# A change to a kernel

A Trainium2 kernel in Tile. Each change is traced through the code before it is run; then its result is given, and at the end why.

## The inputs

The reference program's inputs, by name, type and shape:

~~~text
L0_attn_x: float32 [16, 512, 128]
L0_attn_Wq: float32 [128, 128]
L0_attn_Wk: float32 [128, 32]
L0_attn_Wv: float32 [128, 32]
L0_attn_Wo: float32 [128, 128]
L0_ffn_Win: float32 [128, 64]
L0_ffn_bin_: float32 [64]
L0_ffn_W1: float32 [64, 16]
L0_ffn_b1: float32 [64, 16]
L0_ffn_W2: float32 [64, 16]
L0_ffn_b2: float32 [64]
L0_ffn_Wout: float32 [64, 128]
L0_ffn_bout: float32 [128]
L1_attn_W_toP: float32 [128, 64]
L1_attn_W_U: float32 [128, 64, 4]
L1_attn_W_F: float32 [128, 64]
L1_attn_W_V: float32 [64, 4]
L1_attn_W_lam: float32 [64, 64]
L1_attn_B_mat: float32 [64, 64]
L1_attn_C_mat: float32 [64, 64]
L1_attn_W_fromP: float32 [64, 128]
L1_ffn_gate_w: float32 [8, 128]
L1_ffn_w1: float32 [8, 128, 512]
L1_ffn_w2: float32 [8, 512, 128]
~~~

## The kernel

This version passes the check below. Parts that the changes do not touch are left out, as marked.

~~~python
from contextlib import ExitStack
import concourse.bass as bass
import concourse.tile as tile
from concourse import mybir
from concourse.masks import make_causal_mask, make_identity
from concourse._compat import with_exitstack
F32 = mybir.dt.float32
U32 = mybir.dt.uint32
BF16 = mybir.dt.bfloat16
AF = mybir.ActivationFunctionType
ALU = mybir.AluOpType
AX = mybir.AxisListType
P = 128
S = 512
NT = S // P
D = 128
M = 64
HALF = 8
# ... lines 19 to 24 stand in the diff
CAP = 128
EPS = 1e-5
NEG = -1.0e30
@with_exitstack
def tile_macaron(
    ctx: ExitStack,
    tc: tile.TileContext,
    x_in, wq_in, wk_in, wv_in, wo_in,
    win_in, bin_in, kw1_in, kb1_in, kw2_in, kb2_in, wout_in, bout_in,
    wtop_in, wu_in, wf_in, wvv_in, wlam_in, bmat_in, cmat_in, wfrom_in,
    gate_in, mw1_in, mw2_in,
    rope_in, rows_in,
    out,
):
    nc = tc.nc
    B = x_in.shape[0]
    PSUM = bass.MemoryType.PSUM
    const = ctx.enter_context(tc.tile_pool(name="const", bufs=1))
    x = []
    for b in range(B):
        xt = const.tile([P, NT, D], F32, name=f"x{b}")
        nc.sync.dma_start(out=xt, in_=x_in[b].rearrange("(c p) d -> p c d", p=P))
        x.append(xt)
    xnd = [tc.dram_tile([S, D], F32, name=f"xnd{b}") for b in range(B)]
    ident = const.tile([P, P], F32, name="ident")
    make_identity(nc, ident)
    mhalf = const.tile([P, NT], F32, name="mhalf")
    nc.gpsimd.memset(mhalf, -0.5)
# ... lines 53 to 60 stand in the diff
    tokI = const.tile([CAP, B * E], U32, name="tokI")
    gainT = const.tile([CAP, B * E], F32, name="gainT")
    def layernorm(small, xt, dst):
        st = small.tile([P, NT, 6], F32, name="ln_st")
        mv = small.tile([P, NT, 2], F32, name="ln_mv")
        for c in range(NT):
            nc.vector.bn_stats(out=st[:, c, :], in_=xt[:, c, :])
        for c in range(NT):
            nc.vector.bn_aggr(out=mv[:, c, :], in_=st[:, c, :])
        ve = small.tile([P, NT], F32, name="ln_ve")
        nc.vector.tensor_scalar_add(ve, mv[:, :, 1], EPS)
        rstd = small.tile([P, NT], F32, name="ln_rstd")
        nc.gpsimd.tensor_tensor(rstd, ve, mhalf, ALU.pow)
        for c in range(NT):
            nc.vector.tensor_scalar(
                dst[:, c, :], xt[:, c, :], mv[:, c, 0:1], rstd[:, c : c + 1],
                ALU.subtract, ALU.mult,
            )
    def transposed(psum, tag, src, dst, copy):
        ps = psum.tile([P, NT, P], F32, name="ps_t", tag=tag)
        for c in range(NT):
            nc.tensor.transpose(ps[:, c, :], src[:, c, :], ident)
        copy(dst, ps.rearrange("p c q -> p (c q)"))
    def gate_scores(psum, tag, xnT, b):
        ps = psum.tile([P, NT, E], F32, name="ps_g", tag=tag)
        for c in range(NT):
            nc.tensor.matmul(ps[:, c, :], lhsT=xnT[:, bass.ts(c, P)], rhs=gateT, start=True, stop=True)
        nc.vector.tensor_copy(scores[:, :, b, :], ps)
    with ExitStack() as ph:
# ... lines 90 to 96 stand in the diff
        win = cst.tile([D, 2, M], F32, name="win")
        binc = cst.tile([P, 1], F32, name="binc")
        kw1 = cst.tile([P, HALF], F32, name="kw1")
        kb1 = cst.tile([P, HALF], F32, name="kb1")
        kw2 = cst.tile([P, HALF], F32, name="kw2")
        for a in range(2):
            rows = slice(a * M, (a + 1) * M)
            cols = slice(a * HALF, (a + 1) * HALF)
            nc.scalar.dma_start(out=win[:, a, :], in_=win_in)
            nc.scalar.dma_start(out=binc[rows, :], in_=bin_in.unsqueeze(1))
            nc.scalar.dma_start(out=kw1[rows, :], in_=kw1_in[:, cols])
            nc.scalar.dma_start(out=kb1[rows, :], in_=kb1_in[:, cols])
# ... lines 109 to 320 stand in the diff
            gp = ph.enter_context(tc.tile_pool(name="moe_g", bufs=3))
            wp = ph.enter_context(tc.tile_pool(name="moe_w", bufs=2))
            hp = ph.enter_context(tc.tile_pool(name="moe_h", bufs=3))
            mm = ph.enter_context(tc.tile_pool(name="moe_mm", bufs=2, space=PSUM))
            php = ph.enter_context(tc.tile_pool(name="moe_ph", bufs=2, space=PSUM))
            pyp = ph.enter_context(tc.tile_pool(name="moe_py", bufs=2, space=PSUM))
            pacc = ph.enter_context(tc.tile_pool(name="moe_acc", bufs=2, space=PSUM))
            iota = cst.tile([P, S], F32, name="iota")
            nc.gpsimd.iota(iota, pattern=[[1, S]], base=0, channel_multiplier=0,
                           allow_small_or_imprecise_dtypes=True)
            mx = cst.tile([P, NT * B], F32, name="mx")
            sc3 = scores.rearrange("p c b e -> p (c b) e")
            pr3 = probs.rearrange("p c (b e) -> p (c b) e", e=E)
            nc.vector.tensor_reduce(mx, sc3, AX.X, ALU.max)
            nc.vector.tensor_sub(pr3, sc3, mx.unsqueeze(2).to_broadcast([P, NT * B, E]))
            nc.scalar.activation(pr3, pr3, AF.Exp)
            sm = cst.tile([P, NT * B], F32, name="sm")
            nc.vector.tensor_reduce(sm, pr3, AX.X, ALU.add)
            rs = cst.tile([P, NT * B], F32, name="rs")
            nc.vector.reciprocal(rs, sm)
            nc.vector.tensor_mul(pr3, pr3, rs.unsqueeze(2).to_broadcast([P, NT * B, E]))
            wk = cst.tile([P, S], F32, name="wk")
            transposed(mm, "mm", probs, wk, nc.vector.tensor_copy)
            gain = cst.tile([P, CAP], F32, name="gain")
            tok = cst.tile([P, CAP], U32, name="tok")
            for i in range(CAP // 8):
                m8 = gain[:, bass.ts(i, 8)]
                nc.vector.max(out=m8, in_=wk)
                nc.vector.max_index(tok[:, bass.ts(i, 8)], m8, wk)
                nc.vector.match_replace(out=wk, in_to_replace=m8, in_values=wk, imm_value=-1.0)
            tokf = cst.tile([P, CAP], F32, name="tokf")
            nc.vector.tensor_copy(tokf, tok)
            ps = mm.tile([P, 2, P], F32, name="ps_r", tag="mm")
            nc.tensor.transpose(ps[:, 0, :], tokf, ident)
            nc.tensor.transpose(ps[:, 1, :], gain, ident)
            nc.vector.tensor_copy(tokT, ps[:, 0, :])
            nc.vector.tensor_copy(tokI, ps[:, 0, :])
            nc.vector.tensor_scalar_mul(gainT, ps[:, 1, :], 0.5)
            def fetch(b):
                xg = gp.tile([CAP, E, D], F32, name="xg")
                for e in range(E):
                    n = b * E + e
                    nc.gpsimd.indirect_dma_start(
                        out=xg[:, e, :], out_offset=None, in_=xnd[b],
                        in_offset=bass.IndirectOffsetOnAxis(ap=tokI[:, n : n + 1], axis=0),
                    )
                return xg
            def dispatch(b, xg):
                xinT = wp.tile([D, E, CAP], F32, name="xinT")
                for half in range(2):
                    copy = nc.vector.tensor_copy if half else nc.scalar.copy
                    sl = slice(half * 4, half * 4 + 4)
                    transposed(mm, "mm", xg[:, sl, :], xinT[:, sl, :].rearrange("d e j -> d (e j)"), copy)
                return xinT
            def mlp(b, xinT):
                acc = pacc.tile([P, NT, D], F32, name="acc")
                hs, ys = {}, {}
                for step in range(E + 2):
                    if step < E:
                        e = step
                        pst = php.tile([P, NF, CAP], F32, name="ps_h")
                        for f in range(NF):
                            nc.tensor.matmul(pst[:, f, :], lhsT=mw1[:, e, bass.ts(f, P)],
                                             rhs=xinT[:, e, :], start=True, stop=True)
                        h = hp.tile([P, NF, CAP], F32, name="h")
                        nc.scalar.activation(h, pst, AF.Gelu)
                        hs[e] = h
                    if 1 <= step <= E:
                        e = step - 1
                        n = b * E + e
                        sel = hp.tile([CAP, S], F32, name="sel")
                        nc.vector.tensor_scalar(sel, iota, tokT[:, n : n + 1], None, ALU.is_equal)
                        h = hs.pop(e)
                        py = pyp.tile([CAP, D], F32, name="ps_y")
                        for f in range(NF):
                            nc.tensor.matmul(py, lhsT=h[:, f, :], rhs=mw2[:, e, f, :],
                                             start=(f == 0), stop=(f == NF - 1))
                        ye = hp.tile([CAP, D], F32, name="ye")
                        nc.vector.tensor_scalar_mul(ye, py, gainT[:, n : n + 1])
                        ys[e] = ye, sel
                    if step >= 2:
                        e = step - 2
                        ye, sel = ys.pop(e)
                        for c in range(NT):
                            nc.tensor.matmul(acc[:, c, :], lhsT=sel[:, bass.ts(c, P)], rhs=ye,
                                             start=(e == 0 and c == 0), stop=(e == E - 1),
                                             skip_group_check=True)
# ... lines 408 to 411 left out
            ready = dispatch(0, xgs.pop(0))
            for b in range(B):
                now = ready
                if b + 2 < B:
                    xgs.append(fetch(b + 2))
                if b + 1 < B:
                    ready = dispatch(b + 1, xgs.pop(0))
                mlp(b, now)
    experts(last=False)
    with ExitStack() as ph:
        cst = ph.enter_context(tc.tile_pool(name="ssm_const", bufs=1))
        small = ph.enter_context(tc.tile_pool(name="ssm_small", bufs=4))
        wp = ph.enter_context(tc.tile_pool(name="ssm_w", bufs=3))
        mm = ph.enter_context(tc.tile_pool(name="ssm_mm", bufs=8, space=PSUM))
        wu = cst.tile([D, M, 4], F32, name="wu")
        nc.scalar.dma_start(out=wu, in_=wu_in)
        wvb = cst.tile([D, M, 4], F32, name="wvb")
        nc.sync.dma_start(out=wvb.rearrange("p m a -> p (m a)"),
                          in_=wvv_in.rearrange("m a -> (m a)").partition_broadcast(P))
        weff = cst.tile([D, M], F32, name="weff")
        nc.scalar.dma_start(out=weff, in_=wtop_in)
        wf = cst.tile([D, M], F32, name="wf")
        nc.scalar.dma_start(out=wf, in_=wf_in)
        blocks = []
        for name, src in (("wlam", wlam_in), ("bmat", bmat_in), ("cmat", cmat_in)):
            t = cst.tile([P, P], F32, name=name)
            nc.gpsimd.memset(t, 0.0)
            for a in range(2):
                nc.sync.dma_start(out=t[a * M : (a + 1) * M, a * M : (a + 1) * M], in_=src)
            blocks.append(t)
        wlam, bmat, cmat = blocks
        wfrom = cst.tile([P, D], F32, name="wfrom")
        for a in range(2):
            nc.scalar.dma_start(out=wfrom[a * M : (a + 1) * M, :], in_=wfrom_in)
        nc.vector.tensor_mul(wu, wu, wvb)
        ws = cst.tile([D, M], F32, name="ws")
        nc.vector.tensor_reduce(ws, wu, AX.X, ALU.add)
        nc.vector.tensor_add(weff, weff, ws)
        for pair in range(B // 2):
            pt = mm.tile([P, S], F32, name="ps_t2", tag="mm")
            pf = mm.tile([P, S], F32, name="ps_f", tag="mm")
            for a in range(2):
                b = 2 * pair + a
                xl = wp.tile([P, NT, D], F32, name="xl")
                layernorm(small, x[b], xl)
                xT = wp.tile([D, S], F32, name="xT")
                transposed(mm, "mm", xl, xT, nc.scalar.copy)
                rows = slice(a * M, (a + 1) * M)
                nc.tensor.matmul(pt[rows, :], lhsT=weff, rhs=xT, start=True, stop=True)
                nc.tensor.matmul(pf[rows, :], lhsT=wf, rhs=xT, start=True, stop=True)
            t = wp.tile([P, S], F32, name="t")
            nc.vector.tensor_copy(t, pt)
            fg = wp.tile([P, S], F32, name="fg")
            nc.scalar.activation(fg, pf, AF.Sigmoid)
            pl = mm.tile([P, S], F32, name="ps_l", tag="mm")
# ... lines 467 to 469 left out
            pu = mm.tile([P, S], F32, name="ps_u", tag="mm")
            nc.tensor.matmul(pu, lhsT=bmat, rhs=t, start=True, stop=True)
            s = wp.tile([P, S], F32, name="s")
            nc.vector.tensor_tensor_scan(s, lam, pu, 0.0, ALU.mult, ALU.add)
            pc = mm.tile([P, S], F32, name="ps_c2", tag="mm")
# ... lines 475 to 477 left out
            for a in range(2):
                b = 2 * pair + a
                rows = slice(a * M, (a + 1) * M)
                po = mm.tile([P, NT, D], F32, name="ps_h2", tag="mm")
                for c in range(NT):
                    nc.tensor.matmul(po[:, c, :], lhsT=tt[rows, bass.ts(c, P)], rhs=wfrom[rows, :],
                                     start=True, stop=True)
                nc.vector.tensor_add(x[b], po, x[b])
                xn = wp.tile([P, NT, D], F32, name="xl")
                layernorm(small, x[b], xn)
                nc.sync.dma_start(out=xnd[b].rearrange("(c p) d -> p c d", p=P), in_=xn)
                xT = wp.tile([D, S], F32, name="xT")
                transposed(mm, "mm", xn, xT, nc.scalar.copy)
                gate_scores(mm, "mm", xT, b)
# ... lines 492 to 501 left out
def _constants():
    import numpy as np
    f = np.float32
    half = HD // 2
# ... lines 506 to 508 left out
    d = np.arange(P) % HD
    rope = np.stack([cos[d % half], np.where((d < half)[:, None], -sin[d % half], sin[d % half])], axis=1)
    w = np.arange(P) % 32
    rows = np.stack(
        [w // 8 == g for g in range(NG)] + [w < 16, w == 16, w >= 16, w == 0], axis=1
    )
    return {"rope": np.ascontiguousarray(rope, dtype=f), "rows": np.ascontiguousarray(rows.astype(f))}
def kernel(**inputs):
# ... lines 517 to 519 left out
    from concourse import mybir as _mybir
    from concourse.bass_utils import run_bass_kernel_spmd as _run
# ... lines 522 to 525 left out
    for name, a in given.items():
        arrays[f"in_{name}_dram"] = a
        args.append(nc.dram_tensor(f"in_{name}_dram", a.shape, _mybir.dt.from_np(a.dtype), kind="ExternalInput").ap())
    for i, (shape, dtype) in enumerate(_OUTS):
        dt = _mybir.dt.from_np(_np.dtype(dtype))
        args.append(nc.dram_tensor(f"out_{i}_dram", shape, dt, kind="ExternalOutput").ap())
# ... lines 532 to 536 left out
~~~

## The check

Each version is built for the chip and then run in the instruction-level simulator with its race detector on. The run must end, and the outputs must be finite and agree with the reference within bounds. A version can fail by a data race, a semaphore race, a deadlock, NaN or inf, wrong values, a read of memory that it has not written, or a refusal by the build. The simulator fills memory that was never written with NaN and refuses most reads of bytes that still belong to an earlier tile. Tile gives a tile its slot at its first write; tiles of one tag take their slots in the order in which the code first writes them, while other ready work may be reordered; a deadlock over slots is found when the kernel is built.

## Change 1, to the kernel above

~~~diff
--- before.py
+++ after.py
@@ -19,6 +19,9 @@
 HD = 8
 NR = 4
 NG = 4
+NH = NR * NG
+NQP = 10
+MXR = 96
 E = 8
 F = 512
 NF = F // P
@@ -53,8 +56,6 @@
     gate_sb = const.tile([E, D], F32, name="gate_sb")
     nc.scalar.dma_start(out=gate_sb, in_=gate_in)
     gateT = const.tile([D, E], F32, name="gateT")
-    mw1 = const.tile([D, E, F], F32, name="mw1")
-    mw2 = const.tile([P, E, NF, D], F32, name="mw2")
     scores = const.tile([P, NT, B, E], F32, name="scores")
     probs = const.tile([P, NT, B * E], F32, name="probs")
     tokT = const.tile([CAP, B * E], F32, name="tokT")
@@ -90,7 +91,8 @@
         cst = ph.enter_context(tc.tile_pool(name="p1_const", bufs=1))
         small = ph.enter_context(tc.tile_pool(name="p1_small", bufs=4))
         w2p = ph.enter_context(tc.tile_pool(name="p1_w2", bufs=2))
-        hp = ph.enter_context(tc.tile_pool(name="p1_h", bufs=4))
+        w1p = ph.enter_context(tc.tile_pool(name="p1_w1", bufs=1))
+        hp = ph.enter_context(tc.tile_pool(name="p1_h", bufs=8))
         ptp = ph.enter_context(tc.tile_pool(name="p1_pt", bufs=2))
         mm = ph.enter_context(tc.tile_pool(name="p1_mm", bufs=2, space=PSUM))
         scp = ph.enter_context(tc.tile_pool(name="p1_sc", bufs=3, space=PSUM))
@@ -109,212 +111,308 @@
             nc.scalar.dma_start(out=kw2[rows, :], in_=kw2_in[:, cols])
         kb2 = cst.tile([M, 1], F32, name="kb2")
         nc.scalar.dma_start(out=kb2, in_=kb2_in.unsqueeze(1))
-        wout = cst.tile([M + 1, D], F32, name="wout")
-        nc.scalar.dma_start(out=wout[0:M, :], in_=wout_in)
-        nc.scalar.dma_start(out=wout[M : M + 1, :], in_=bout_in.unsqueeze(0))
+        wout = cst.tile([P, D], F32, name="wout")
+        for a in range(2):
+            nc.scalar.dma_start(out=wout[a * M : (a + 1) * M, :], in_=wout_in)
+        bout = cst.tile([1, D], F32, name="bout")
+        nc.scalar.dma_start(out=bout, in_=bout_in.unsqueeze(0))
         rbias = cst.tile([P, HALF], F32, name="rbias")
         nc.vector.scalar_tensor_tensor(rbias, in0=kw1, scalar=binc, in1=kb1, op0=ALU.mult, op1=ALU.add)
-        diag = cst.tile([P, HALF, M], F32, name="diag")
-        for a in range(2):
-            rows = slice(a * M, (a + 1) * M)
-            for u in range(HALF):
-                nc.vector.tensor_scalar_mul(diag[rows, u, :], ident[rows, rows], kw2[rows, u : u + 1])
-        gk = []
-        for i in range(2):
-            t = cst.tile([M + 1, S], F32, name=f"gk{i}")
-            nc.gpsimd.memset(t[M : M + 1, :], 1.0)
-            gk.append(t)
-        wq = cst.tile([D, NR * NG, HD], F32, name="wq")
+        w2w = cst.tile([P, HALF, D], F32, name="w2w")
+        for u in range(HALF):
+            nc.vector.tensor_scalar(w2w[:, u, :], wout, kw2[:, u : u + 1], 0.5, ALU.mult, ALU.mult)
+        ones = cst.tile([1, P], F32, name="ones1")
+        nc.gpsimd.memset(ones, 1.0)
+        kcr = cst.tile([1, D], F32, name="kcr")
+        kcst = cst.tile([P, NT, D], F32, name="kcst")
+        KR = NR * HD
+        wq = cst.tile([D, NH, HD], F32, name="wq")
         nc.scalar.dma_start(out=wq, in_=wq_in.rearrange("k (h d) -> k h d", d=HD))
-        wk = cst.tile([D, NR, HD], F32, name="wk")
-        nc.scalar.dma_start(out=wk, in_=wk_in.rearrange("k (h d) -> k h d", d=HD))
-        wv = cst.tile([D, NR * HD], F32, name="wv")
+        wk = cst.tile([D, 2, NR, HD], F32, name="wk")
+        nc.scalar.dma_start(out=wk[:, 0, :, :], in_=wk_in.rearrange("k (h d) -> k h d", d=HD))
+        wv = cst.tile([D, KR], F32, name="wv")
         nc.scalar.dma_start(out=wv, in_=wv_in)
         wo = cst.tile([D, D], F32, name="wo")
         nc.scalar.dma_start(out=wo, in_=wo_in)
         rope = cst.tile([P, 2, S], F32, name="rope")
         nc.scalar.dma_start(out=rope, in_=rope_in)
-        rowc = cst.tile([P, 8], F32, name="rowc")
-        nc.scalar.dma_start(out=rowc, in_=rows_in)
         hh = HD // 2
-        wqr = cst.tile([D, NR * NG, HD], F32, name="wqr")
+        wqr = cst.tile([D, NH, HD], F32, name="wqr")
         nc.vector.tensor_copy(wqr[:, :, 0:hh], wq[:, :, hh:HD])
         nc.vector.tensor_copy(wqr[:, :, hh:HD], wq[:, :, 0:hh])
-        wkx = cst.tile([D, NR, NG, HD], F32, name="wkx")
-        wkr = cst.tile([D, NR, NG, HD], F32, name="wkr")
-        for g in range(NG):
-            nc.vector.tensor_copy(wkx[:, :, g, :], wk)
-            nc.vector.tensor_copy(wkr[:, :, g, 0:hh], wk[:, :, hh:HD])
-            nc.vector.tensor_copy(wkr[:, :, g, hh:HD], wk[:, :, 0:hh])
+        nc.vector.tensor_copy(wk[:, 1, :, 0:hh], wk[:, 0, :, hh:HD])
+        nc.vector.tensor_copy(wk[:, 1, :, hh:HD], wk[:, 0, :, 0:hh])
         identb = cst.tile([P, P], BF16, name="identb")
         make_identity(nc, identb)
         causal = cst.tile([P, P], BF16, name="causal")
         make_causal_mask(nc, causal, NEG)
-        mpad = []
-        for g in range(NG):
-            t = cst.tile([P, NT, P], F32, name=f"mpad{g}")
-            nc.gpsimd.memset(t, 0.0)
-            mpad.append(t)
+        QP, KP = [], []
+        for i in range(NQP):
+            t = cst.tile([P, NG, S], BF16, name=f"qp{i}")
+            nc.gpsimd.memset(t[MXR - 32 : MXR, :, :], 0.0)
+            QP.append(t)
+        for i in range(3):
+            t = cst.tile([P, NR, S], BF16, name=f"kp{i}")
+            nc.vector.memset(t[MXR - 32 : MXR, :, :], 0.0)
+            nc.vector.memset(t[MXR : MXR + 3, :, :], 1.0)
+            KP.append(t)
+        ROWS = slice(0, MXR + 3)
+        def packed(b):
+            return [QP[(NR * b + r) % NQP] for r in range(NR)], KP[b % 3]
         psg = mm.tile([D, E], F32, name="ps_gate", tag="mm")
         nc.tensor.transpose(psg, gate_sb, ident[0:E, 0:E])
         nc.vector.tensor_copy(gateT, psg)
-        def kan(b, i):
+        psc = mm.tile([1, D], F32, name="ps_kc", tag="mm")
+        nc.tensor.matmul(psc, lhsT=kb2, rhs=wout[0:M, :], start=True, stop=True)
+        nc.vector.tensor_add(kcr, psc, bout)
+        psc = mm.tile([P, D], F32, name="ps_kc2", tag="mm")
+        nc.tensor.matmul(psc, lhsT=ones, rhs=kcr, start=True, stop=True)
+        for c in range(NT):
+            nc.vector.tensor_scalar_mul(kcst[:, c, :], psc, 0.5)
+        def kan(b):
             xl = w2p.tile([P, NT, D], F32, name="kan_x")
             layernorm(small, x[b], xl)
+            yield
             xT = w2p.tile([D, S], F32, name="kan_xT")
             transposed(mm, "mm", xl, xT, nc.scalar.copy)
+            yield
+            nc.gpsimd.tensor_tensor(x[b], x[b], kcst, ALU.add)
             ps = mm.tile([P, S], F32, name="ps_s", tag="mm")
             nc.tensor.matmul(ps, lhsT=win.rearrange("d a m -> d (a m)"), rhs=xT, start=True, stop=True)
-            psk = mm.tile([M, S], F32, name="ps_k", tag="mm")
+            sk = w1p.tile([P, S], F32, name="kan_s")
+            nc.vector.tensor_copy(sk, ps)
+            yield
+            hs = []
             for u in range(HALF):
                 h = hp.tile([P, S], F32, name="kan_h")
-                nc.scalar.activation(h, ps, AF.Relu, bias=rbias[:, u : u + 1], scale=kw1[:, u : u + 1])
-                nc.tensor.matmul(psk, lhsT=diag[:, u, :], rhs=h, start=(u == 0), stop=(u == HALF - 1))
-            g = gk[i]
-            nc.vector.tensor_scalar_add(g[0:M, :], psk, kb2)
+                nc.scalar.activation(h, sk, AF.Relu, bias=rbias[:, u : u + 1], scale=kw1[:, u : u + 1])
+                hs.append(h)
+                if u % 2:
+                    yield
             po = mm.tile([P, NT, D], F32, name="ps_ko", tag="mm")
-            for c in range(NT):
-                nc.tensor.matmul(po[:, c, :], lhsT=g[:, bass.ts(c, P)], rhs=wout, start=True, stop=True)
-            nc.vector.scalar_tensor_tensor(x[b], in0=po, scalar=0.5, in1=x[b], op0=ALU.mult, op1=ALU.add)
-        def roped(w, wr, xT, name):
-            pa = mm.tile([P, S], F32, name="ps_pa", tag="mm")
-            nc.tensor.matmul(pa, lhsT=w, rhs=xT, start=True, stop=True)
-            pb = mm.tile([P, S], F32, name="ps_pb", tag="mm")
-            nc.tensor.matmul(pb, lhsT=wr, rhs=xT, start=True, stop=True)
-            ta = w2p.tile([P, S], F32, name="rope_a")
-            nc.vector.tensor_mul(ta, pa, rope[:, 0, :])
-            tb = w2p.tile([P, S], F32, name="rope_b")
-            nc.vector.tensor_mul(tb, pb, rope[:, 1, :])
-            r = w2p.tile([P, S], F32, name=name)
-            nc.gpsimd.tensor_tensor(r, ta, tb, ALU.add)
-            return r
-        def attn_in(b):
+            for u in range(HALF):
+                for c in range(NT):
+                    nc.tensor.matmul(po[:, c, :], lhsT=hs[u][:, bass.ts(c, P)], rhs=w2w[:, u, :],
+                                     start=(u == 0 and c == 0), stop=(u == HALF - 1), skip_group_check=True)
+                if u % 2:
+                    yield
+            nc.vector.tensor_add(x[b], po, x[b])
+            yield
+        def parts(src, r, dst, copies):
+            copies(dst[:, 0, :], src)
+            nc.gpsimd.tensor_tensor(r, src, dst[:, 0, :], ALU.subtract)
+            copies(dst[:, 1, :], r)
+            nc.vector.tensor_tensor(dst[:, 2, :], r, dst[:, 1, :], ALU.subtract)
+        def pack(to, scr, rows, first):
+            for i in range(3):
+                for j in range(3):
+                    w = scr[i if first else j][rows]
+                    k = (i * 3 + j) * HD
+                    nc.sync.dma_start(out=to[k : k + HD, :, :], in_=w.rearrange("(h d) t -> d h t", d=HD))
+        def attn_in(b, st):
             xl = w2p.tile([P, NT, D], F32, name="kan_x")
             layernorm(small, x[b], xl)
+            yield
             xT = w2p.tile([D, S], F32, name="kan_xT")
             transposed(mm, "mm", xl, xT, nc.scalar.copy)
-            q = roped(wq.rearrange("k h d -> k (h d)"), wqr.rearrange("k h d -> k (h d)"), xT, "q")
-            k = roped(wkx.rearrange("k r g d -> k (r g d)"), wkr.rearrange("k r g d -> k (r g d)"), xT, "k")
-            ks = []
-            for s in range(2):
-                t = w2p.tile([P, S], F32, name=f"k{s}")
-                nc.vector.tensor_scalar(
-                    t, k, rowc[:, 4 + 2 * s : 5 + 2 * s], rowc[:, 5 + 2 * s : 6 + 2 * s],
-                    ALU.mult, ALU.add,
-                )
-                ks.append(t)
-            pv = mm.tile([P, NT, NR * HD], F32, name="ps_v", tag="mm")
+            yield
+            pa = mm.tile([P, S], F32, name="ps_pa", tag="mm")
+            nc.tensor.matmul(pa, lhsT=wq.rearrange("k h d -> k (h d)"), rhs=xT, start=True, stop=True)
+            ta = w1p.tile([P, S], F32, name="rope_a")
+            nc.vector.tensor_mul(ta, pa, rope[:, 0, :])
+            pb = mm.tile([P, S], F32, name="ps_pb", tag="mm")
+            nc.tensor.matmul(pb, lhsT=wqr.rearrange("k h d -> k (h d)"), rhs=xT, start=True, stop=True)
+            tb = w1p.tile([P, S], F32, name="rope_b")
+            nc.vector.tensor_mul(tb, pb, rope[:, 1, :])
+            q = w1p.tile([P, S], F32, name="q")
+            nc.gpsimd.tensor_tensor(q, ta, tb, ALU.add)
+            yield
+            pk = mm.tile([2 * KR, S], F32, name="ps_pk", tag="mm")
+            nc.tensor.matmul(pk, lhsT=wk.rearrange("k w h d -> k (w h d)"), rhs=xT, start=True, stop=True)
+            ka = w1p.tile([KR, S], F32, name="rope_ka")
+            nc.vector.tensor_mul(ka, pk[0:KR, :], rope[0:KR, 0, :])
+            kb = w1p.tile([KR, S], F32, name="rope_kb")
+            nc.vector.tensor_mul(kb, pk[KR : 2 * KR, :], rope[KR : 2 * KR, 1, :])
+            k = w1p.tile([KR, S], F32, name="k")
+            nc.gpsimd.tensor_tensor(k, ka, kb, ALU.add)
+            yield
+            kpart = w1p.tile([KR, 3, S], BF16, name="kpart")
+            parts(k, ka, kpart, nc.vector.tensor_copy)
+            qp, kp = packed(b)
+            scr = tc.dram_tile([3, KR, S], BF16, name=f"ks{b}")
+            nc.sync.dma_start(out=scr.rearrange("i p t -> p i t"), in_=kpart)
+            pack(kp, scr, slice(0, KR), False)
+            yield
+            qpart = w1p.tile([P, 3, S], BF16, name="qpart")
+            parts(q, ta, qpart, nc.scalar.copy)
+            scr = tc.dram_tile([3, P, S], BF16, name=f"qs{b}")
+            nc.sync.dma_start(out=scr.rearrange("i p t -> p i t"), in_=qpart)
+            yield
+            for r in range(NR):
+                while taken[0] < NR * b + r - NQP + 1:
+                    yield
+                pack(qp[r], scr, slice(32 * r, 32 * r + 32), True)
+                yield
+            pv = mm.tile([P, NT, KR], F32, name="ps_v", tag="mm")
             for c in range(NT):
                 nc.tensor.matmul(pv[:, c, :], lhsT=xT[:, bass.ts(c, P)], rhs=wv, start=True, stop=True)
             va = w2p.tile([P, NT, NR, 32], F32, name="va")
             nc.gpsimd.memset(va[:, :, :, HD:32], 0.0)
             nc.gpsimd.memset(va[:, :, :, HD : HD + 1], 1.0)
             nc.vector.tensor_copy(va[:, :, :, 0:HD], pv.rearrange("p c (r d) -> p c r d", d=HD))
-            y = w2p.tile([P, NT, NR, NG, HD], F32, name="y")
-            return {"b": b, "q": q, "ks": ks, "va": va, "y": y}
-        def masked_queries(at, g):
-            qm = w2p.tile([P, S], F32, name="qm")
-            nc.gpsimd.tensor_scalar(qm, at["q"], rowc[:, g : g + 1], 1.0, ALU.mult, ALU.mult)
-            return qm
-        def final_queries(at, g, qm):
-            pm = mm.tile([P, NT, P], F32, name="ps_m", tag="mm")
+            st["va"] = va
+            yield
+        def stage_in(b, st):
+            yield from kan(b)
+            yield from attn_in(b, st)
+        SCORES = [(3, (0, 1), 1), (3, (2, 3), 1), (2, (0, 1), 1), (2, (2, 3), 1),
+                  (1, (0, 1, 2, 3), 2), (0, (0, 1, 2, 3), 4)]
+        def maxima(b, st):
+            qp, kp = packed(b)
+            mneg = w2p.tile([P, NT, NH], F32, name="mneg")
+            st["mneg"] = mneg
+            for r in range(NR):
+                for c, gs, per in SCORES:
+                    n = (c + 1) * P
+                    w = S // per
+                    ps = scp.tile([P, 2, S], F32, name="ps_sc", tag="sc")
+                    for k in range(len(gs) // per):
+                        v = ps[:, k, :].rearrange("p (u w) -> p u w", w=w)
+                        nc.tensor.matmul(v[:, :, n - P : n], lhsT=identb,
+                                         rhs=causal.unsqueeze(1).to_broadcast([P, per, P]),
+                                         start=True, stop=False, skip_group_check=True)
+                        for u in range(per):
+                            nc.tensor.matmul(v[:, u, 0:n], lhsT=qp[r][0 : 9 * HD, gs[k * per + u], bass.ts(c, P)], rhs=kp[0:9 * HD, r, 0:n],
+                                             start=False, stop=(u == per - 1), skip_group_check=True)
+                    v = ps.rearrange("p k (u w) -> p (k u) w", w=w)[:, 0 : len(gs), 0:n]
+                    nc.vector.tensor_reduce(
+                        mneg[:, c, r * NG + gs[0] : r * NG + gs[0] + len(gs)], v, AX.X, ALU.max, negate=True)
+                    yield
+        def max_rows(b, st):
+            ms = w2p.tile([P, 3, NT, NH], BF16, name="ms")
+            r = w2p.tile([P, NT, NH], F32, name="ms_r")
+            mneg = st["mneg"]
+            nc.vector.tensor_copy(ms[:, 0, :, :], mneg)
+            nc.vector.tensor_sub(r, mneg, ms[:, 0, :, :])
+            nc.vector.tensor_copy(ms[:, 1, :, :], r)
+            nc.vector.tensor_sub(ms[:, 2, :, :], r, ms[:, 1, :, :])
+            pm = mm.tile([3 * NH, NT, P], BF16, name="ps_m", tag="mm")
             for c in range(NT):
-                nc.tensor.transpose(pm[:, c, :], mpad[g][:, c, :], ident)
-            qf = w2p.tile([P, S], F32, name="qf")
-            nc.vector.tensor_add(qf, pm.rearrange("p c q -> p (c q)"), qm)
-            return qf
+                mc = w2p.tile([P, 3, NH], BF16, name="mc")
+                nc.vector.tensor_copy(mc, ms[:, :, c, :])
+                nc.tensor.transpose(pm[:, c, :], mc.rearrange("p i h -> p (i h)"), identb)
+            mr = w2p.tile([3 * NH, S], BF16, name="mr")
+            nc.vector.tensor_copy(mr, pm.rearrange("p c q -> p (c q)"))
+            scr = tc.dram_tile([3, NH, S], BF16, name=f"ms{b}")
+            nc.sync.dma_start(out=scr.rearrange("i h t -> (i h) t"), in_=mr)
+            for r in range(NR):
+                nc.sync.dma_start(out=packed(b)[0][r][MXR : MXR + 3, :, :], in_=scr[:, r * NG : (r + 1) * NG, :])
         OFF = [0, 512, 896, 1152]
-        def heads(pair):
-            return [slice(32 * r, 32 * r + 32) for r in (2 * pair, 2 * pair + 1)]
-        def maxima_and_weights(new, old):
-            if old is not None:
-                ato, go, qfo = old
-                ko = ato["ks"][go // 2]
-                po = mm.tile([P, S], F32, name="ps_av", tag="mm")
-            if new is not None:
-                atn, gn, qmn = new
-                kn = atn["ks"][gn // 2]
-                spare = 16 if gn < 2 else 0
-            for pair in range(2):
-                if old is not None:
-                    pt = ptp.tile([P, 2, 1280], F32, name="pt")
-                for c in range(NT):
-                    cn = NT - 1 - c
+        WEIGHTS = [(0, (0, 1), 1), (0, (2, 3), 1), (1, (0, 1), 1), (1, (2, 3), 1),
+                   (2, (0, 1, 2, 3), 2), (3, (0, 1, 2, 3), 4)]
+        def weights(b, st):
+            qp, kp = packed(b)
+            st["pt"] = {}
+            for r in range(NR):
+                pt = ptp.tile([P, NG, 1280], F32, name="pt")
+                st["pt"][r] = pt
+                for c, gs, per in WEIGHTS:
                     n = S - c * P
-                    if new is not None:
-                        pn = scp.tile([P, 2, S], F32, name="ps_sc", tag="sc")
-                        for i, r in enumerate(heads(1 - pair)):
-                            nc.tensor.matmul(pn[:, i, 0:n], lhsT=qmn[r, bass.ts(cn, P)], rhs=kn[r, 0:n],
-                                             start=True, stop=False)
-                    if old is not None:
-                        ps = scp.tile([P, 2, S], F32, name="ps_st", tag="sc")
-                        for i, r in enumerate(heads(pair)):
-                            nc.tensor.matmul(ps[:, i, 0:n], lhsT=ko[r, bass.ts(c, P)], rhs=qfo[r, c * P : S],
-                                             start=True, stop=False)
-                    if new is not None:
-                        for i in range(2):
-                            nc.tensor.matmul(pn[:, i, cn * P : n], lhsT=identb, rhs=causal,
-                                             start=False, stop=True)
-                        nc.vector.tensor_reduce(
-                            mpad[gn][:, cn, bass.ds(64 * (1 - pair) + spare, 2, 32)], pn[:, :, 0:n],
-                            AX.X, ALU.max, negate=True,
-                        )
-                    if old is not None:
-                        for i in range(2):
-                            nc.tensor.matmul(ps[:, i, 0:P], lhsT=causal, rhs=identb, start=False, stop=True)
-                        nc.scalar.activation(pt[:, :, OFF[c] : OFF[c] + n], ps[:, :, 0:n], AF.Exp,
-                                             scale=HD ** -0.5)
-                if old is not None:
-                    for c in range(NT):
-                        n = S - c * P
-                        for i, r in enumerate(heads(pair)):
-                            nc.tensor.matmul(po[r, c * P : S], lhsT=ato["va"][:, c, 2 * pair + i, :],
-                                             rhs=pt[:, i, OFF[c] : OFF[c] + n],
-                                             start=(c == 0), stop=(c == NT - 1))
-            if old is not None:
-                oT = w2p.tile([P, NT, P], F32, name="oT", tag="rope_a")
-                nc.vector.tensor_copy(oT.rearrange("p c q -> p (c q)"), po)
-                pq = mm.tile([P, NT, NR, 32], F32, name="ps_oq", tag="mm")
-                for c in range(NT):
-                    nc.tensor.transpose(pq[:, c, :, :].rearrange("p r w -> p (r w)"), oT[:, c, :], ident)
-                rd = small.tile([P, NT, NR, 1], F32, name="rden")
-                nc.vector.reciprocal(rd, pq[:, :, :, HD : HD + 1])
-                nc.vector.tensor_mul(ato["y"][:, :, :, go, :], pq[:, :, :, 0:HD],
-                                     rd.to_broadcast([P, NT, NR, HD]))
-        def attn_out(at):
-            b = at["b"]
-            yT = w2p.tile([P, S], F32, name="yT", tag="kan_xT")
-            transposed(mm, "mm", at["y"].rearrange("p c r g d -> p c (r g d)"), yT, nc.scalar.copy)
+                    w = S // per
+                    ps = scp.tile([P, 2, S], F32, name="ps_st", tag="sc")
+                    for k in range(len(gs) // per):
+                        v = ps[:, k, :].rearrange("p (u w) -> p u w", w=w)
+                        for u in range(per):
+                            nc.tensor.matmul(v[:, u, 0:n], lhsT=kp[ROWS, r, bass.ts(c, P)],
+                                             rhs=qp[r][ROWS, gs[k * per + u], c * P : S],
+                                             start=True, stop=True)
+                    v = ps.rearrange("p k (u w) -> p (k u) w", w=w)[:, 0 : len(gs), 0:n]
+                    o = pt[:, gs[0] : gs[0] + len(gs), OFF[c] : OFF[c] + n]
+                    nc.scalar.activation(o, v, AF.Exp, scale=HD ** -0.5)
+                    dg = o[:, :, 0:P]
+                    nc.gpsimd.affine_select(out=dg, in_=dg, compare_op=ALU.is_ge, fill=0.0, base=0,
+                                            pattern=[[0, len(gs)], [1, P]], channel_multiplier=-1)
+                    if c == NT - 1:
+                        taken[0] = NR * b + r + 1
+                    yield
+        def outputs(b, st, r):
+            pt, va, y = st["pt"].pop(r), st["va"], st["y"]
+            po = mm.tile([P, S], F32, name="ps_av", tag="mm")
+            for c in range(NT):
+                n = S - c * P
+                for g in range(NG):
+                    nc.tensor.matmul(po[32 * g : 32 * g + 32, c * P : S], lhsT=va[:, c, r, :],
+                                     rhs=pt[:, g, OFF[c] : OFF[c] + n], start=(c == 0), stop=(c == NT - 1))
+                yield
+            oT = w1p.tile([P, NT, P], F32, name="oT")
+            nc.scalar.copy(oT.rearrange("p c q -> p (c q)"), po)
+            pq = mm.tile([P, NT, NG, 32], F32, name="ps_oq", tag="mm")
+            for c in range(NT):
+                nc.tensor.transpose(pq[:, c, :, :].rearrange("p r w -> p (r w)"), oT[:, c, :], ident)
+            rd = small.tile([P, NT, NG, 1], F32, name="rden")
+            nc.vector.reciprocal(rd, pq[:, :, :, HD : HD + 1])
+            nc.vector.tensor_mul(y[:, :, r, :, :], pq[:, :, :, 0:HD], rd.to_broadcast([P, NT, NG, HD]))
+            yield
+        def stage_out(b, st):
+            yT = w1p.tile([P, S], F32, name="yT")
+            transposed(mm, "mm", st["y"].rearrange("p c r g d -> p c (r g d)"), yT, nc.scalar.copy)
+            yield
             po = mm.tile([P, NT, D], F32, name="ps_o", tag="mm")
             for c in range(NT):
                 nc.tensor.matmul(po[:, c, :], lhsT=yT[:, bass.ts(c, P)], rhs=wo, start=True, stop=True)
             nc.vector.tensor_add(x[b], po, x[b])
-        def tail(at):
-            b = at["b"]
-            attn_out(at)
-            kan(b, 1)
+            yield
+            yield from kan(b)
             xn = w2p.tile([P, NT, D], F32, name="kan_x")
             layernorm(small, x[b], xn)
             nc.sync.dma_start(out=xnd[b].rearrange("(c p) d -> p c d", p=P), in_=xn)
+            yield
             xT = w2p.tile([D, S], F32, name="kan_xT")
             transposed(mm, "mm", xn, xT, nc.scalar.copy)
             gate_scores(mm, "mm", xT, b)
-        pending = None
+            yield
+        def step(g):
+            return g is not None and next(g, g) is not g
+        def run(g):
+            while step(g):
+                pass
+        taken = [0]
+        sts = [dict() for _ in range(B)]
+        run(stage_in(0, sts[0]))
+        run(maxima(0, sts[0]))
+        max_rows(0, sts[0])
+        run(stage_in(1, sts[1]))
         for b in range(B):
-            kan(b, 0)
-            at = attn_in(b)
-            if b == 0:
-                for e in range(E):
-                    nc.scalar.dma_start(out=mw1[:, e, :], in_=mw1_in[e])
-                    nc.sync.dma_start(out=mw2[:, e, :, :], in_=mw2_in[e].rearrange("(c p) d -> p c d", p=P))
-            for g in range(NG):
-                qm = masked_queries(at, g)
-                maxima_and_weights((at, g, qm), pending)
-                if pending is not None and pending[1] == NG - 1:
-                    tail(pending[0])
-                pending = (at, g, final_queries(at, g, qm))
-        maxima_and_weights(None, pending)
-        tail(pending[0])
+            sts[b]["y"] = w2p.tile([P, NT, NR, NG, HD], F32, name="y")
+            wts = weights(b, sts[b])
+            mxs = maxima(b + 1, sts[b + 1]) if b + 1 < B else None
+            sides = []
+            if b > 0:
+                sides.append(stage_out(b - 1, sts[b - 1]))
+            if b + 2 < B:
+                sides.append(stage_in(b + 2, sts[b + 2]))
+            av = None
+            for r in range(NR):
+                for _ in WEIGHTS:
+                    step(wts)
+                    step(mxs)
+                    step(av)
+                    for g in sides:
+                        step(g)
+                run(av)
+                av = outputs(b, sts[b], r)
+            if b + 1 < B:
+                max_rows(b + 1, sts[b + 1])
+            run(av)
+            for g in sides:
+                run(g)
+        run(stage_out(B - 1, sts[B - 1]))
+    wexp = ctx.enter_context(tc.tile_pool(name="wexp", bufs=1))
+    mw1 = wexp.tile([D, E, F], F32, name="mw1")
+    mw2 = wexp.tile([P, E, NF, D], F32, name="mw2")
+    for e in range(E):
+        nc.scalar.dma_start(out=mw1[:, e, :], in_=mw1_in[e])
+        nc.sync.dma_start(out=mw2[:, e, :, :], in_=mw2_in[e].rearrange("(c p) d -> p c d", p=P))
     def experts(last):
         with ExitStack() as ph:
             cst = ph.enter_context(tc.tile_pool(name="moe_const", bufs=1))
~~~

### Trace

1. Hunks in order.
 - Constants: adds `NH` = 16, `NQP` = 10, `MXR` = 96.
 - `const`: `mw1` and `mw2` leave it.
 - Pools: adds `w1p` with `bufs=1`; `hp` goes from 4 to 8; `scp` (3 tiles of 2 banks) and `mm` (2 banks) stay.
 - Phase 1 constants: `wout` doubled; `bout`, `w2w`, `kcst`, packed `QP` (10 tiles) and `KP` (3 tiles) are new; `diag`, `gk`, `mpad`, `rowc` go.
 - `kan` and `attn_in` become generators. `kan_s` is in `w1p`, `kan_h` in `hp`, and the packed parts travel through DRAM scratch.
 - `maxima`, `max_rows`, `weights`, `outputs`, `stage_out` replace the old loops; `taken` guards the `QP` ring.
 - Driver: one loop steps `wts`, `mxs`, `av`, then each of `sides`.
 - `wexp` is a pool opened after phase 1, holding `mw1` and `mw2`.

2. Value of B. `transposed(mm, "mm", probs, wk, ...)` transposes `[P, B*E]` slices into 128 rows, and `tokT` `[CAP, B*E]` receives a 128-column copy. So B*E = 128 and B = 16.

3. SBUF in phase 1, bytes per partition.
 - `const`: x 32768, ident 512, mhalf 16, gate_sb 512, gateT 32, scores and probs 4096, the three tok/gain tiles 1536: 39472.
 - `cst`: QP 40960, KP 12288, the rest 15368: 68616.
 - `w2p`: four tiles of 2048, mneg 256, ms 384, ms_r 256, mc 96, mr 1024, times 2: 20416.
 - `w1p`: seven of 2048, two parts of 3072, oT and yT: 24576.
 - `hp` 16384; `pt` 40960; `small` 224 × 4 = 896.
 - Total 211320. The Trainium skill's SBUF page leaves about 208 KiB after the descriptor scratch, so about 1,500 bytes remain. Small rounding fits; the pools on the unprinted lines cannot be added.

4. PSUM: 3 × 2 + 2 = 8 banks, exactly the eight available. `pm` in bf16 is 4 × 128 × 2 = 1024 bytes, one bank.

5. Does the `QP` ring overwrite live heads? Head n = 4b + r reuses the tile of n − 10. The loop `while taken[0] < NR * b + r - NQP + 1` waits for `taken` ≥ n − 9, which is set by the last weight step of head n − 10. For `stage_in(2)` in iteration 0 the needs are −1, 0, 1, 2, and `taken` reaches 4. The Python loop cannot spin for ever. `KP[b % 3]` holds b, b+1, b+2 at once: three tiles, three users.

6. Is `va` with two buffers enough? `stage_in(b+2)` makes it on its 23rd step, before `outputs(b, 3)` is traced. Its write must then wait for later reads of `va(b)`. `pv` holds one `mm` slot meanwhile; `pm`, `ps_av` and `pq` can pass through the other, since `oT` is copied before `pq` is written. Later ready work can be scheduled ahead, so no cycle arises here.

7. Operands. `ka` and `kb` read PSUM once each; `pk[KR : 2 * KR]` starts at partition 32, as its rope slice does. GpSimd operands (`x[b]`, `kcst`, `ta`, `tb`, `dg`) are all SBUF. Matmul rows 0 to 98 of `QP` and `KP` are covered: 0–71 by `pack`, 64–95 by the zero memset traced earlier, 96–98 by ones in `KP` and by `max_rows` in `QP`.

8. Now the interleaving of two `kan` generators. Iteration b = 0 has only `stage_in(2)` in `sides`. Iteration b = 1 has `[stage_out(0), stage_in(3)]`, in that order. Name their tiles o and i.
 - `stage_in`: step 1 layernorm, step 2 xT, step 3 `kan_s`(i), steps 4 to 7 two `kan_h` each.
 - `stage_out`: step 1 yT, step 2 projection, step 3 layernorm, step 4 xT, step 5 `kan_s`(o), steps 6 to 9 two `kan_h` each.

9. Order of first writes under tag `kan_h`: step 4 i0 i1; step 5 i2 i3; step 6 o0 o1 and then i4 i5; step 7 o2 o3 and then i6 i7. Do eight slots suffice? The first eight are i0–i3, o0, o1, i4, i5. `po` of i consumes u by u, releasing i0 onward, so slot count alone closes.

10. Same steps for tag `kan_s`, whose pool is `tc.tile_pool(name="p1_w1", bufs=1)`. The line `sk = w1p.tile([P, S], F32, name="kan_s")` gives i at step 3 and o at step 5. `kan_s`(o) is first written by `nc.vector.tensor_copy(sk, ps)` only after `kan_s`(i) is released, which needs all eight of i's `nc.scalar.activation(h, sk, AF.Relu, ...)`, i7 included.

11. Combining 9 and 10: i4 takes its `kan_h` slot after o0, because one tag is first written in code order. o0 is written by a Relu that reads `kan_s`(o). `kan_s`(o) waits for i4 to i7 to finish reading `kan_s`(i). The cycle is o0 → `kan_s`(o) → release of `kan_s`(i) → Relu i4 → o0. Can reordering break it? Reordering across tags cannot put i4 before o0 within `kan_h`, and a single `kan_s` slot offers no second place. Moving o0 earlier does not help, since its input cannot exist yet. Six `kan_h` slots' worth of room does not enter the cycle at all.

12. Does anything shift the step counts at b = 1? Neither generator meets the `taken` loop before step 19, and both start at the same `for _ in WEIGHTS` trip. `x[0]` and `x[3]` differ, so no data edge intervenes. The alignment holds.

13. Remaining places: `wexp` needs 32768 bytes after phase 1's pools close. The `pt` ring is safe, as `outputs(r-1)` finishes by `run(av)` before `outputs(r)` is traced.

14. Weighing: space fits by a narrow sum, and the rings of `QP`, `KP`, `va` and `pt` close. The certain fault is the slot cycle between single-buffered `kan_s` and the shared `kan_h` order at b = 1. The forecast is that scheduling at build finds a deadlock before any value is computed.

Verdict before the run: it deadlocks (chance of passing: 12 in 100).

### Result

The version deadlocked.

~~~text
DeadlockException: Deadlock detected!
Tile va_2127 (needed by I-2128, InstMemset from kernel.py::260) is waiting for a slot of tag 'va' (without tag= or offset=, a tile's tag is its name) of pool 'p1_w2' (bufs=2); all of that tag's slots are held by va_1374, va_816.
Tile kan_s_1585 (needed by I-1586, InstTensorCopy from kernel.py::183) is waiting for a slot of tag 'kan_s' (without tag= or offset=, a tile's tag is its name) of pool 'p1_w1' (bufs=1); all of that tag's slots are held by kan_s_1543.
Tile pt_1999 (needed by I-2003, InstActivation from kernel.py::331) is waiting for a slot of tag 'pt' (without tag= or offset=, a tile's tag is its name) of pool 'p1_pt' (bufs=2); all of that tag's slots are held by pt_1613, pt_1789.
Tile ps_sc_2054 (needed by I-2055, InstMatmult from kernel.py::281) is waiting for a slot of tag 'sc' of pool 'p1_sc' (bufs=3); all of that tag's slots are held by ps_st_2000, ps_st_2025, ps_st_2049.
If the tiles on a line above must be live at the same time, raise bufs= for their tag or give some of them another tag.
  line 630, in kernel: with _tile.TileContext(nc) as tc:
~~~

## Trying a fix

Step 11 found this fault. The message's `kan_s` line matches it: `kan_s_1585` waits on `p1_w1` (bufs=1), held by `kan_s_1543`. A repair must trace one `kan`'s eight `kan_h` writes before another `kan_s` begins. A second 2048-byte slot exceeds the about 1,500 bytes in step 3.

~~~diff
--- before.py
+++ after.py
@@ -177,4 +177,7 @@
             transposed(mm, "mm", xl, xT, nc.scalar.copy)
             yield
+            while busy[0]:
+                yield
+            busy[0] = True
             nc.gpsimd.tensor_tensor(x[b], x[b], kcst, ALU.add)
             ps = mm.tile([P, S], F32, name="ps_s", tag="mm")
@@ -188,4 +191,5 @@
                 nc.scalar.activation(h, sk, AF.Relu, bias=rbias[:, u : u + 1], scale=kw1[:, u : u + 1])
                 hs.append(h)
+                busy[0] = u < HALF - 1
                 if u % 2:
                     yield
@@ -378,4 +382,5 @@
                 pass
         taken = [0]
+        busy = [False]
         sts = [dict() for _ in range(B)]
         run(stage_in(0, sts[0]))
~~~

At b = 1 `stage_out` waits in trips 5 to 7 and takes `kan_s` in trip 8, after i7 is traced. Then o0 needs only i0's release by `po`. It ends in trip 19 of 24, so `run(g)` cannot spin. No bytes are added. The shift puts `po` of o beside `ps_av` and the attention transposes of i on two `mm` slots; none of these waits closes a cycle. The narrow space total and values never yet computed remain the risks. Chance of passing: 72 in 100.

The patched version passed the check.

The run confirms that the patched version builds and computes right values; it was not run on a chip. The patch cures the fault. It gives up only the interleaved tracing of that stretch: with one `kan_s` slot, the second `kan_s` could never be written before the first one's Relus had finished. "A repair must trace" is too strong: separate `kan_h` tags would also cut this cycle, though each would need fewer than eight slots to fit the space, and that was not run. "needs only i0's release" omits that o0 also reads o's `kan_s` and follows i7 under its tag.

## Why change 1 failed

Rule, from the section on the check: tiles of one tag are first written in code order. So a tile can be held back by an earlier tile of its tag even while slots are free.

Before the change `kan` was a plain function, traced to its end at each call, and its Relus read `ps` directly. No `kan_s` existed, and no other call's tiles could come between its `kan_h` tiles.

On a chip. The build stops while the instructions are being ordered, so no program exists and nothing reaches a chip.

The trace in hindsight. The forecast was right, and by the real cause. Steps 8 to 11 decided it. One aside is false: step 11, "Six `kan_h` slots' worth of room"; the pool has eight, at most four of them held by i0 to i3, which leaves the cycle unchanged. The byte sums recount to 211320, and the message reports no lack of space. Step 3 is also wrong that pools of phase 1 stand on unprinted lines: the diff prints every `tile_pool` line of that phase, so the sum is complete but for padding. Steps 6 and 13 closed `va` and `pt`; both tags appear in the message, but likely downstream, and the patched version keeps their buffer counts. The `sc` line likely follows from the `pt` line, since its slots hold `ps_st` tiles that the Exp into `pt` must read.

To carry over. When generators that share tags are interleaved, write down the first-write order of each tag and check that these orders, the data edges and the waits for slots together close no cycle, even where slots are free. A wait on work traced later is no fault by itself.
